# A change to a kernel

A Trainium2 kernel in raw Bass. Each change is traced through the code before it is run; then its result is given, and at the end why.

## The inputs

From the reference program:

~~~python
kernel_name = 'mk_xattn_ffn_d4_seqx_r8_2cd600'
~~~

The reference program's inputs, by name, type and shape:

~~~text
x: float32 [8, 128, 512]
ctx_4096: float32 [8, 128, 512]
mask_1x1xSxS2_ff0: float32 [1, 1, 128, 128]
L0_xattn_Wq: float32 [4096, 512]
L0_xattn_Wk: float32 [1024, 512]
L0_xattn_Wv: float32 [1024, 512]
L0_xattn_Wo: float32 [512, 4096]
L0_xattn_q_norm_w: float32 [128]
L0_xattn_k_norm_w: float32 [128]
L0_ffn_ln_w: float32 [512]
L0_ffn_gate_w: float32 [1792, 512]
L0_ffn_up_w: float32 [1792, 512]
L0_ffn_down_w: float32 [512, 1792]
L1_xattn_Wq: float32 [512, 512]
L1_xattn_Wk: float32 [512, 128]
L1_xattn_Wv: float32 [512, 128]
L1_xattn_Wo: float32 [512, 512]
L1_ffn_base_W: float32 [512, 512]
L1_ffn_router_W: float32 [8, 512]
L1_ffn_lora_A: float32 [8, 512, 16]
L1_ffn_lora_B: float32 [8, 16, 512]
L2_xattn_Wq: float32 [512, 4096]
L2_xattn_Wk: float32 [512, 512]
L2_xattn_Wv: float32 [512, 512]
L2_xattn_Wo: float32 [4096, 512]
L2_ffn_w_gate: float32 [1376, 512]
L2_ffn_w_up: float32 [1376, 512]
L2_ffn_w_down: float32 [512, 1376]
L3_xattn_Wq: float32 [512, 512]
L3_xattn_bq: float32 [512]
L3_xattn_Wk: float32 [512, 512]
L3_xattn_bk: float32 [512]
L3_ffn_W_res: float32 [16, 512]
L3_ffn_W_pre: float32 [4, 512]
L3_ffn_W_post: float32 [4, 512]
L3_ffn_H_res_base: float32 [4, 4]
L3_ffn_H_pre_base: float32 [4]
L3_ffn_H_post_base: float32 [4]
L3_ffn_gate: float32 [1]
L3_ffn_W_branch: float32 [128, 128]
~~~

## The kernel

This version passes the check below. Parts that the changes do not touch are left out, as marked.

~~~python
from contextlib import ExitStack
import numpy as np
import concourse.bass as bass
from concourse import mybir
F32 = mybir.dt.float32
F32R = mybir.dt.float32r
ALU = mybir.AluOpType
ACT = mybir.ActivationFunctionType
AX = mybir.AxisListType
P = 128
NB = 8
TOK = NB * P
D = 512
KC = D // P
HALF = TOK // 2
LN_EPS = 1e-5
RMS3_EPS = 1.1920929e-07
# ... lines 18 to 24 left out
def f32(ap):
    return ap.bitcast(F32)
def mm3(pe, out, stationary, moving, first, last):
    (sh, sl), (mh, ml) = stationary, moving
    pe.matmul(out, sh, mh, start=first, stop=False)
    pe.matmul(out, sh, ml, start=False, stop=False)
    return pe.matmul(out, sl, mh, start=False, stop=last)
class Named:
    pass
class Scope:
    def __init__(self, nc, M, ctx, prefix):
        self.nc, self.M, self.ctx, self.prefix = nc, M, ctx, prefix
        self.primed = False
    def sb(self, name, shape, dtype=F32):
        return self.ctx.enter_context(self.nc.sbuf_tensor(f"{self.prefix}_{name}", shape, dtype))
    def pair(self, name, shape):
        return self.sb(name + "_hi", shape, F32R), self.sb(name + "_lo", shape, F32R)
    def sems(self, names, primed=False, by_sync=None):
        sems = [self.nc.alloc_semaphore(name=f"{self.prefix}_{n}") for n in names.split()]
        self.M.used_semaphores.extend(sems)
        if by_sync is not None:
            by_sync.extend(sems)
        for sem in sems if primed else []:
            self.nc.gpsimd.sem_inc(sem, 1)
            self.primed = True
        return sems
# ... lines 51 to 57 left out
        self.M.joint = ExitStack()
# ... lines 59 to 63 left out
def part(pair, *index):
    return pair[0][index], pair[1][index]
def tile_of(b):
    return slice(b * P, (b + 1) * P)
def tile4(c):
    return slice(4 * c * P, 4 * (c + 1) * P)
def load_stage(nc, M, x):
    with ExitStack() as ctx:
        S = Scope(nc, M, ctx, "load")
# ... lines 73 to 79 left out
        def _(pool):
# ... lines 81 to 84 left out
            pool.affine_select(out=M.ident[:], in_=M.ident[:], compare_op=ALU.not_equal, fill=1.0,
                               base=0, pattern=[[-1, P]], channel_multiplier=1).then_inc(s.made, 1)
# ... lines 87 to 91 left out
def norm_stage(nc, M, name, rms_eps=None, feature_scale=None, load_scale=None, keep_rms=None, xn=None,
               normalize=True, turn=True, prefetch=None, context=None):
    with ExitStack() as ctx:
        S = Scope(nc, M, ctx, name)
        s = Named()
        s.stats, s.aggregated, s.pow_step, s.rstd_ready = S.sems("stats aggregated pow_step rstd_ready")
        s.normed, s.turned, s.hi_made, s.split, s.scale_loaded = S.sems("normed turned hi_made split scale_loaded")
        xn = xn if xn is not None else S.sb("xn", [P, NB, D])
        mv = S.sb("mv", [P, NB, 2])
        shifted = S.sb("shifted", [P, NB])
        rstd = S.sb("rstd", [P, NB])
        sq = S.sb("sq", [P, NB])
        rms = keep_rms if keep_rms is not None else S.sb("rms", [P, NB])
        both = S.sb("both", [P, NB])
        factor = both if rms_eps is not None and keep_rms is None else rstd
        bank = [M.bank[i] for i in range(4)]
# ... lines 108 to 122 left out
            def step(ins):
                ins.then_inc(s.pow_step, 1)
                steps[0] += 1
                pool.wait_ge(s.pow_step, steps[0])
# ... lines 127 to 210 left out
    sems = [nc.alloc_semaphore(name=f"{prefix}_{name}") for name in names.split()]
    n.stats, n.aggregated, n.pow_step, n.factor_ready, n.normed, n.turned, n.hi, n.split = sems
    M.used_semaphores.extend(sems)
    n.steps = 0
    n.base = 0
# ... lines 216 to 219 left out
    later.normed, later.turned, later.hi, later.split = n.normed, n.turned, n.hi, n.split
    later.steps = n.steps
    later.base = n.base + NB
    return later
def seam_stats(dve, M, n, b, added, value):
    dve.wait_ge(added, value)
    dve.bn_stats(M.stats[:, b, :], M.x[:, b, :]).then_inc(n.stats, 1)
    dve.wait_ge(n.stats, n.base + b + 1)
    dve.bn_aggr(M.mv[:, b, :], M.stats[:, b, :]).then_inc(n.aggregated, 1)
def seam_factors(pool, M, n, first, last, rms_eps=None):
    at = slice(first, last)
    def step(ins):
        ins.then_inc(n.pow_step, 1)
        n.steps += 1
        pool.wait_ge(n.pow_step, n.steps)
    variance, rstd, sq = M.mv[:, at, 1], M.factor[:, at], M.sq[:, at]
    pool.wait_ge(n.aggregated, n.base + last)
    step(pool.tensor_scalar(sq, variance, LN_EPS, None, ALU.add))
    if rms_eps is None:
        pool.tensor_tensor(rstd, sq, M.neg_half[:, at], ALU.pow).then_inc(n.factor_ready, last - first)
        return
    step(pool.tensor_tensor(rstd, sq, M.neg_half[:, at], ALU.pow))
    step(pool.tensor_tensor(sq, rstd, rstd, ALU.mult))
    step(pool.tensor_tensor(sq, sq, variance, ALU.mult))
# ... lines 244 to 264 stand in the diff
def seam_turn(pe, M, n, b, xn, bank):
    pe.wait_ge(n.normed, n.base + b + 1)
    for c in range(KC):
        last = pe.transpose(bank[:, tile_of(c)], xn[:, tile_of(c)], M.ident[:])
    last.then_inc(n.turned, 1)
def seam_hi(act, M, n, b, bank):
    act.wait_ge(n.turned, n.base + b + 1)
    act.activation(M.nT[0][:, :, tile_of(b)], bank.rearrange("p (c t) -> p c t", c=KC), ACT.Copy).then_inc(n.hi, 1)
def seam_lo(dve, M, n, b, bank):
    dve.wait_ge(n.hi, n.base + b + 1)
    dve.tensor_tensor(M.nT[1][:, :, tile_of(b)], bank.rearrange("p (c t) -> p c t", c=KC),
                      f32(M.nT[0][:, :, tile_of(b)]), ALU.subtract).then_inc(n.split, 1)
def attn0_stage(nc, M, A, ln_w):
# ... lines 278 to 282 left out
    with ExitStack() as ctx:
        S = Scope(nc, M, ctx, "a0")
# ... lines 285 to 290 left out
        s.kv_loaded, s.q_loaded, s.o_loaded, s.small_loaded = S.sems("kv_loaded q_loaded o_loaded small_loaded")
# ... lines 292 to 306 left out
        M.n1 = n
        s.first_hi, s.first_split, s.first_loaded, s.scale_loaded = S.sems("first_hi first_split first_loaded scale_loaded")
        M.first_split = s.first_split
# ... lines 310 to 324 left out
        probs = S.sb("probs", [P, QUAD, P])
        neg_max = S.sb("neg_max", [P, QUAD])
        sums = S.sb("sums", [P, QUAD])
        inv_sums = S.sb("inv_sums", [P, QUAD])
        pT = S.pair("pT", [P, QUAD * P])
        oT = S.pair("oT", [P, QUAD, P])
        B_Y, B_KV, B_Q, B_QT, B_PT, B_O = M.bank[0:6]
        SCORES = M.psum[:, 6:8, :].rearrange("p b (h k) -> p b h k", h=QUAD)
# ... lines 333 to 340 left out
        s.masked, s.pT_split, s.oT_split, s.y_added = S.sems("masked pT_split oT_split y_added", primed=True)
        s.kv_made, s.q_made, s.y_made = S.sems("kv_made q_made y_made", primed=True)
        block = S.joint_block()
        M.block = block
        M.attn0_made = (s.y_made, primed(GROUPS // 2 - 1, UNITS, UNITS))
        M.attn0_added = (s.y_added, primed(GROUPS // 2 - 1, UNITS, UNITS))
# ... lines 347 to 432 left out
            def step(i, u, first=False):
                score(i, u)
                if units_from(i, u) > 1:
                    project_kv(i, u + 1)
                if not first:
                    project_out(i, u - 1)
                if units_from(i, u) > 2:
                    project_q(i, u + 2, (0, 1))
                if ends(i, u):
                    pe.wait_ge(s.masked, primed(i, UNITS, u))
                    pe.wait_ge(s.v_split, primed(i, UNITS, u + 1))
                    for b, bank in enumerate(EARLY):
                        seam_turn(pe, M, n, b, raw_o[:, b], bank)
                turn_p(i, u)
                if units_from(i, u) > 1:
                    turn_kq(i, u + 1)
                if units_from(i, u) > 2:
                    project_q(i, u + 2, (2,))
                weigh_v(i, u)
                if units_from(i, u) > 2:
                    project_q(i, u + 2, (3,))
# ... lines 454 to 461 left out
        def _(act):
# ... lines 463 to 491 left out
            def step(i, u, first=False):
                act.wait_ge(s.max_ready, nth(i, UNITS, u + 1))
                for h in range(QUAD):
                    act.activation(probs[:, h, :], probs[:, h, :], ACT.Exp, bias=neg_max[:, h:h + 1],
                                   accum_out=sums[:, h:h + 1]).then_inc(s.exped, 1)
                if units_from(i, u) > 1:
                    read_kv(i, u + 1)
                if ends(i, u):
                    for b in range(2):
                        seam_hi(act, M, n, b, EARLY[b])
                act.wait_ge(s.p_turned, nth(i, UNITS, u + 1))
                act.activation(pT[0][:], B_PT[:], ACT.Copy).then_inc(s.pT_hi, 1)
                if ends(i, u):
                    for b in range(2, 4):
                        seam_hi(act, M, n, b, EARLY[b])
                if units_from(i, u) > 1:
                    read_turned(i, u + 1)
                act.wait_ge(s.pv_made, nth(i, UNITS, u + 1))
                act.activation(oT[0][:], B_O.rearrange("p (h t) -> p h t", h=QUAD), ACT.Copy).then_inc(s.oT_hi, 1)
                c = next_chunk(i, u)
                if c is not None:
                    act.wait_ge(s.first_loaded, 16)
                    act.wait_ge(s.scale_loaded, 16)
                    act.activation(M.wide[0][:, 0, tile4(c)], M.raw[:, tile4(c)], ACT.Copy,
                                   scale=ln_w[:, c:c + 1]).then_inc(s.first_hi, 1)
                k, t = u // NB + 1, u % NB
                if units_from(i, u) > NB:
                    if t in Q_STEPS:
                        hi_q(i, k, t - Q_STEPS[0])
                    if t in O_STEPS:
                        hi_o(i, k, t - O_STEPS[0])
                    if t == 0:
                        hi_kv(i, k)
                if units_from(i, u) > 2:
                    read_q(i, u + 2)
# ... lines 527 to 549 left out
            def step(i, u):
                if units_from(i, u) > 1:
                    k_factor(i, u + 1)
                if units_from(i, u) > 2:
                    q_factor(i, u + 2)
# ... lines 555 to 656 left out
def attn1_weights(nc, M, A, S):
    W = Named()
    W.raw_v = S.sb("raw_v", [P, KC, P])
    W.arena = S.sb("raw_qk", [P, 4 * KC * 2 * P])
    raw_qk = W.arena[:].rearrange("p (g c w n) -> p g c w n", g=4, c=KC, w=2)
    W.raw_o = M.raw_o[:].rearrange("p (g n) -> p g n", g=4)
    W.head_mask = S.sb("head_mask", [P, QUAD])
    W.w_q = S.pair("w_q", [P, KC, P])
    W.first = S.sb("w_vk", [P, 4 * KC * P], F32R)
    w_v_hi, w_v_lo, w_k_hi, w_k_lo = (W.first[:, tile4(i)].rearrange("p (c n) -> p c n", c=KC) for i in range(4))
    W.w_v, W.w_k = (w_v_hi, w_v_lo), (w_k_hi, w_k_lo)
    names = "v_loaded mask_loaded qk_loaded o_loaded v_hi w_split wk_hi wk_split first_wq_hi first_wq_split"
    (W.v_loaded, W.mask_loaded, W.qk_loaded, W.o_loaded, W.v_hi, W.w_split, W.wk_hi, W.wk_split, W.first_wq_hi,
     W.first_wq_split) = S.sems(names)
    HD, HEADS = 16, 8
# ... lines 672 to 713 left out
    W.q_columns, W.load, W.hi, W.lo = q_columns, load, (hi_v, hi_k, hi_q), (lo_v, lo_k, lo_q)
    return W
def ffn0_stage(nc, M, A, ln_w, W, n2):
# ... lines 717 to 721 left out
    with ExitStack() as ctx:
        S = Scope(nc, M, ctx, "f0")
# ... lines 724 to 734 left out
        xn = S.sb("xn", [P, 4, D])
        w_d = S.pair("w_d", [P, CH, D])
        hT = S.pair("hT", [P, CH, TOK])
        gated = S.sb("gated", [P, 2, HALF])
        prod = S.sb("prod", [P, 2, HALF])
        s.gu_hi, s.d_hi, s.g_made = S.sems("gu_hi d_hi g_made")
        s.gated, s.h_hi, s.h_split = S.sems("gated h_hi h_split")
        to_prime = []
        s.gu_split, s.d_split, s.multiplied, s.y_added = S.sems("gu_split d_split multiplied y_added", by_sync=to_prime)
        s.u_made, s.y_made = S.sems("u_made y_made", by_sync=to_prime)
        G, U, Y = (M.bank[1], M.bank[0]), M.bank[2:4], M.bank[4:8]
# ... lines 746 to 883 left out
def ffn1_weights(nc, M, A, S, arena, first):
    W = Named()
    MID, E = 128, 8
    W.raw_base = arena[:, 0:KC * D].rearrange("p (c n) -> p c n", c=KC)
    W.raw_b = arena[:, KC * D:KC * D + D]
    W.raw_mid = arena[:, (KC + 1) * D:(KC + 1) * D + KC * (MID + E)].rearrange("p (c n) -> p c n", c=KC)
    W.expert = S.sb("expert", [P, E])
    W.w_mid = first[:, 0:KC * 2 * (MID + E)].rearrange("p (c s n) -> p c s n", c=KC, s=2)
    names = "mid_loaded base_loaded b_loaded expert_loaded mid_hi mid_split"
    W.mid_loaded, W.base_loaded, W.b_loaded, W.expert_loaded, W.mid_hi, W.mid_split = S.sems(names)
# ... lines 894 to 898 left out
    def hi(act):
        act.wait_ge(W.mid_loaded, 16)
        act.activation(W.w_mid[:, :, 0], W.raw_mid, ACT.Copy).then_inc(W.mid_hi, 1)
    def lo(dve):
        dve.wait_ge(W.mid_hi, 1)
        dve.tensor_tensor(W.w_mid[:, :, 1], W.raw_mid, f32(W.w_mid[:, :, 0]), ALU.subtract).then_inc(W.mid_split, 1)
    W.load, W.hi, W.lo = load, hi, lo
    return W
def attn1_stage(nc, M, A, W, n, W3, n3):
# ... lines 908 to 910 left out
    HEADS = P // HD
    SCALE = HD ** -0.5
    with ExitStack() as ctx:
        S = Scope(nc, M, ctx, "a1")
# ... lines 915 to 917 left out
        xn = S.sb("xn", [P, NB, D])
        kM = tuple(t[:].rearrange("p s (i t) -> p (s i) t", t=TOK) for t in M.wide)
        probs = M.raw[:].rearrange("p (i h k) -> p i h k", i=2, h=HEADS)
# ... lines 921 to 927 left out
        pT = S.sb("pT", [P, HEADS, P])
# ... lines 929 to 941 left out
        s.q_split, s.y_made, s.y_added = S.sems("q_split y_made y_added", by_sync=to_prime)
        K_BANK, Q_BANK = M.bank[2], M.bank[3]
        PT, O, Y = M.psum[:, 4:6, :], M.bank[6], M.bank[7]
        TURNED_V = M.psum[:, 6:8, :]
        scores = M.psum[:, 0:2, :].rearrange("p j (h k) -> p j h k", k=P)
# ... lines 947 to 950 left out
        TURNED_X = [M.bank[i] for i in (4, 5, 6, 7, 3, 0, 1, 4)]
        pT_copied = (s.pT_low_copied, s.pT_high_copied)
        block = M.block
        M.attn1_made = (s.y_made, primed(LAST, NB, NB))
# ... lines 955 to 1031 left out
            def step(c, b):
                if steps_on(c, b):
                    score(c, b + 1)
                turn_p(c, b)
                if b and piece_of(c, b):
                    piece, half = piece_of(c, b)
                    project_q(c, piece, (half,))
                if b >= 2:
                    project_out(c, b - 2)
                weigh_v(c, b)
                if b:
                    turn_o(c, b - 1)
# ... lines 1044 to 1116 left out
            def step(c, b):
                t = b % NB
                if b >= 2:
                    hi_oT(c, b - 2)
                act.wait_ge(s.p_turned, nth(c, 2 * NB, 2 * b + 1))
                if b:
                    act.wait_ge(s.o_made, nth(c, NB, b))
                act.activation(pT[:, 0:QUAD], PT[:, 0].rearrange("p (h q) -> p h q", q=P),
                               ACT.Copy).then_inc(s.pT_low_copied, 1)
                if b == 0:
                    hi_k(1)
                if steps_on(c, b):
                    exps(c, b + 1, 0)
                    exps(c, b + 1, 1)
                if t == 2 or t == 6 and c is not LAST:
                    hi_q(c, piece_of(c, b)[0])
                if t == 1:
                    hi_o(c, b // NB)
                if t == 3 and c is not LAST:
                    hi_wq(c, b // NB + 1)
# ... lines 1137 to 1168 left out
            def step(c, b):
                t = b % NB
                if t == 1:
                    pool.wait_ge(s.o_hi, nth(c, 1, b // NB + 1))
                    pool.tensor_tensor(w_o[1][:], raw_o[:, bass.ds(c + b // NB, 1), :].rearrange("p j n -> p (j n)"),
                                       f32(w_o[0][:]), ALU.subtract).then_inc(s.o_split, 1)
                if t == 3 and c is not LAST:
                    j = b // NB + 1
                    for chunk in range(CHUNKS):
                        pool.wait_ge(s.wq_hi, nth(c, CHUNKS, CHUNKS * (j - 1) + chunk + 1))
                        to, of = q_columns(w_q[1], chunk, c + j)
                        pool.tensor_tensor(to, of, f32(q_columns(w_q[0], chunk, 0)[0]), ALU.subtract).then_inc(s.wq_split, 1)
# ... lines 1181 to 1220 left out
            def step(c, b):
                t = b % NB
                if b:
                    normalize_o(c, b - 1)
                if b >= 2:
                    lo_oT(c, b - 2)
                if steps_on(c, b):
                    row_max(c, b + 1, 0)
                    row_max(c, b + 1, 1)
                dve.wait_ge(s.p_turned, nth(c, 2 * NB, 2 * b + 2))
                if b:
                    dve.wait_ge(s.o_made, nth(c, NB, b))
                dve.tensor_copy(pT[:, QUAD:], PT[:, 1].rearrange("p (h q) -> p h q", q=P)).then_inc(s.pT_high_copied, 1)
                if b == 0:
                    lo_k(1)
                if b >= 2:
                    add_y(c, b - 2)
                if t == 2 or t == 6 and c is not LAST:
                    lo_q(c, piece_of(c, b)[0])
# ... lines 1240 to 1265 left out
def ffn1_stage(nc, M, A, W, n):
    E, R = 8, 16
# ... lines 1268 to 1270 left out
        S = Scope(nc, M, ctx, "f1")
        s = Named()
        raw_base, raw_b, expert = W.raw_base, W.raw_b, W.expert
        xn = M.raw_o[:].rearrange("p (b n) -> p b n", b=4)
# ... lines 1275 to 1279 left out
        logits = mid[:, :, MID:MID + E]
# ... lines 1281 to 1294 left out
        s.mid_weighted, s.turned, s.mT_hi, s.mT_split, s.y_made = S.sems("mid_weighted turned mT_hi mT_split y_made")
        [s.y_added] = S.sems("y_added")
        block = M.block
        Y = M.bank[4:8] + M.bank[0:2]
        TURNED_X = {b: M.bank[2 + b % 2] for b in range(4, NB)}
# ... lines 1300 to 1366 left out
            def step(ins):
                ins.then_inc(s.routed, 1)
                steps[0] += 1
                dve.wait_ge(s.routed, steps[0])
# ... lines 1371 to 1411 left out
            def lo(b):
                dve.wait_ge(s.mT_hi, b + 1)
                dve.tensor_tensor(mT[1][:, b % 2, :], M.bank[2 + b % 2][:, 0:P], f32(mT[0][:, b % 2, :]),
                                  ALU.subtract).then_inc(s.mT_split, 1)
# ... lines 1416 to 1422 left out
def attn2_stage(nc, M, A):
# ... lines 1424 to 1428 left out
    N = 2 * NB
# ... lines 1430 to 1432 left out
    with ExitStack() as ctx:
        S = Scope(nc, M, ctx, "a2")
# ... lines 1435 to 1459 left out
        probs = S.sb("probs", [P, QUAD, KEYS])
        neg_max = S.sb("neg_max", [P, QUAD])
        sums = S.sb("sums", [P, QUAD])
        inv_sums = S.sb("inv_sums", [P, QUAD])
        pT = tuple(t[:, 1, 2 * D:].rearrange("p (j n) -> p j n", j=2) for t in M.wide)
# ... lines 1465 to 1471 left out
        s.exped, s.pT_split, s.oT_split, s.y_added = S.sems("exped pT_split oT_split y_added", primed=True)
        s.kvp_split, s.q_made, s.y_made, s.kvp_made = S.sems("kvp_split q_made y_made kvp_made", primed=True)
        PROJ = M.bank[0:2]
        SC, PT, O, Y = M.psum[:, 2:4, :], M.psum[:, 4:6, :], M.bank[6], M.bank[7]
        block = S.block()
        scores = SC.rearrange("p j (h k) -> p (j h) k", k=KEYS)
# ... lines 1478 to 1747 left out
def context_side(nc, M, A, S):
    L3 = Named()
    SCALE = 1.0 / float(np.sqrt(D))
    first, second, third = (slice(9 + KC * i, 9 + KC * (i + 1)) for i in range(3))
    L3.w_slots = slice(9, 9 + 2 * KC)
    L3.w = (M.weights[:, first, :], M.weights[:, second, :])
    L3.combined = M.weights[:, first, :]
    L3.side = (M.weights[:, third, :], M.weights[:, second, :])
    L3.LATE = 1
    spread = M.weights[:, 21, :].rearrange("p (k n) -> p k n", k=KC)
    L3.features = [M.weights[:, slot, :] for slot in (9, 10, 11, 12, 22, 23, 0, 1)]
    L3.early_xn = [M.weights[:, slot, :] for slot in (2, 3, 4, 5)]
    L3.bias = S.sb("bias", [P, 2, KC])
    L3.bias_product = S.sb("bias_product", [P, KC])
    L3.ones = S.sb("ones", [P, P])
    L3.side_bias = S.sb("side_bias", [P, KC])
    L3.key_weights = S.sb("key_weights", [P, KC])
    L3.both_biases = S.sb("both_biases", [P, 1])
    L3.key_bias = (S.sb("key_bias", [P, HALF])[:], M.weights[:, 21, :])
# ... lines 1767 to 1770 left out
     L3.f_loaded) = S.sems(names)
    L3.ctx_loaded = (ctx_loaded, ctx_late_loaded)
# ... lines 1773 to 1778 left out
        L3.w_by_d = (M.weights[:, third, :], buffer)
        L3.cT = (M.weights[:, second, :], buffer)
# ... lines 1781 to 1849 left out
        half, c = n // KC, n % KC
# ... lines 1851 to 1865 left out
        act.activation(L3.key_bias[half], KEY_MADE, ACT.Identity, scale=SCALE,
                       bias=L3.both_biases[:]).then_inc(L3.key_copied, 1)
# ... lines 1868 to 1900 left out
def ffn2_stage(nc, M, A, L3, n6):
# ... lines 1902 to 1906 left out
    X, G, U, SG, O = range(5)
    with ExitStack() as ctx:
        S = Scope(nc, M, ctx, "f2")
        T = Named()
# ... lines 1911 to 1982 left out
        with ExitStack() as first:
# ... lines 1984 to 2101 left out
            def _(act):
                def hi(v):
                    act.wait_ge(s.turned, v + 1)
                    if v >= 2:
                        act.wait_ge(s.made, 2 * (v - 1))
                    act.activation(wT[0][:, v % 2], TURN[v % 2].rearrange("p (c n) -> p c n", c=KC),
                                   ACT.Copy).then_inc(s.w_hi, 1)
# ... lines 2109 to 2146 left out
                for u in range(UNITS):
# ... lines 2148 to 2157 left out
                    if u == C2 + 1:
# ... lines 2159 to 2161 left out
                        act.activation(gm[:, 1:2], gm[:, 1:2], ACT.Identity, scale=65536.0,
                                       bias=T.const[:, 2:3]).then_inc(s.gm_act, 1)
# ... lines 2164 to 2186 left out
            def _(dve):
                steps = [0]
                def step(ins):
                    ins.then_inc(s.param_step, 1)
                    steps[0] += 1
                    dve.wait_ge(s.param_step, steps[0])
# ... lines 2193 to 2197 left out
                def params(n, factor=None):
                    dve.wait_ge(s.top_turned, n + 1)
                    highest, lowest = both[:, n, 0:1], both[:, n, 1:2]
                    inverse, scale, limit = (q[:, n, i:i + 1] for i in range(3))
# ... lines 2202 to 2223 left out
                def lo(v):
                    dve.wait_ge(s.w_hi, v + 1)
                    dve.tensor_tensor(wT[1][:, v % 2], TURN[v % 2].rearrange("p (c n) -> p c n", c=KC),
                                      f32(wT[0][:, v % 2]), ALU.subtract).then_inc(s.w_split, 1)
# ... lines 2228 to 2235 left out
                def gated(c):
# ... lines 2237 to 2261 left out
                mean = mv[:, :, 0].unsqueeze(1).to_broadcast([P, 2, NB])
# ... lines 2263 to 2268 left out
                def normalise(b):
                    dve.tensor_scalar(xn[:, b, :], M.x[:, b, :], mv[:, b, 0:1], rstd[:, b:b + 1],
                                      ALU.subtract, ALU.mult).then_inc(s.normed, 1)
# ... lines 2272 to 2462 left out
def attn3_stage(nc, M, A, L3, n, S, W, n7):
    s = Named()
    late_xn = S.sb("xn", [P, 4, D])
    nT = S.sb("nT", [P, NB, D])
    scores = S.sb("scores", [P, 2, P])
    neg_max = S.sb("neg_max", [P, 2])
    sums = S.sb("sums", [P, 2])
    inv_sums = S.sb("inv_sums", [P, 2])
    probs = S.sb("probs", [P, 2, P])
    pT = S.sb("pT", [P, 2, P])
# ... lines 2473 to 2497 stand in the diff
            for k in range(KC):
                last = pe.matmul(SCORES[b % 2][:, 0:P], nT[:, b, tile_of(k)], G[:, k, tile_of(b % 4)],
                                 start=k == 0, stop=k == KC - 1)
# ... lines 2501 to 2535 stand in the diff
                act.wait_ge(s.turned, b - 1)
                act.wait_ge(s.inverted, b - 1)
            act.activation(probs[:, b % 2, :], scores[:, b % 2, :], ACT.Exp, bias=neg_max[:, b % 2:b % 2 + 1], scale=-1.0,
                           accum_out=sums[:, b % 2:b % 2 + 1]).then_inc(s.exped, 1)
        def copy_p(b):
# ... lines 2541 to 2550 stand in the diff
        for b in range(NB):
            if b + 2 < NB:
                copy_x(b + 2)
# ... lines 2554 to 2559 stand in the diff
            dve.wait_ge(s.scored, b + 1)
            if b == 0:
                dve.wait_ge(L3.key_copied, 2)
            if b >= 2:
                dve.wait_ge(s.exped, b - 1)
            dve.tensor_tensor_reduce(scores[:, b % 2, :], SCORES[b % 2][:, 0:P], L3.key_bias[b // 4][:, tile_of(b % 4)],
                                     -1.0, 3.0e38, ALU.add, ALU.min,
                                     accum_out=neg_max[:, b % 2:b % 2 + 1]).then_inc(s.max_ready, 1)
        def invert(b):
            dve.wait_ge(s.exped, b + 1)
            dve.reciprocal(inv_sums[:, b % 2:b % 2 + 1], sums[:, b % 2:b % 2 + 1]).then_inc(s.inverted, 1)
        def add_y(b):
            dve.wait_ge(s.inverted, b + 1)
            dve.wait_ge(s.y_made, b + 1)
            dve.scalar_tensor_tensor(out=M.x[:, b, :], in0=Y[b % 2], scalar=inv_sums[:, b % 2:b % 2 + 1],
                                     in1=M.x[:, b, :], op0=ALU.mult, op1=ALU.add).then_inc(s.y_added, 1)
            seam_stats(dve, M, n7, b, s.y_added, b + 1)
        for b in range(4):
            seam_normalise(dve, M, n, b, xn[b])
        M.add_ffn2(4)
        M.add_ffn2(5)
# ... lines 2581 to 2610 stand in the diff
        sp.dma_start(raw_w[:], A["L3_ffn_W"]).then_inc(W.w_loaded, 16)
        sp.dma_start(W.raw_b[:], A["L3_ffn_W_branch"]).then_inc(W.b_loaded, 16)
# ... lines 2613 to 2627 stand in the diff
    ACT_STREAMS = 2
    SLOTS = 4
# ... lines 2630 to 2638 stand in the diff
        scaled_E = S.sb("scaled_E", [P, NB, NS, NS])
        peak = S.sb("peak", [P, NB, NS])
# ... lines 2641 to 2647 left out
        H = S.sb("H", [P, NB, NS * NS])
        pp = S.sb("pp", [P, NB, 2, NS])
        pp_peak = S.sb("pp_peak", [P, NB, 2])
        parts = S.sb("parts", [P, NB, NS, P])
# ... lines 2652 to 2668 stand in the diff
            half.stepped, half.steps = half_steps[number], 0
            half.number, half.tiles = number, slice(number * NB // 2, (number + 1) * NB // 2)
# ... lines 2671 to 2678 stand in the diff
        def along_cols(small):
            return small[:].unsqueeze(2).to_broadcast([P, NB, NS, NS])
# ... lines 2681 to 2683 left out
        def _(sp):
            for b in range(NB):
                sp.wait_ge(s.mixed, b + 1)
                sp.dma_start(out[b], M.x[:, b, :]).then_inc(s.stored, 16)
# ... lines 2688 to 2709 stand in the diff
                    last = pe.matmul(XT[:, b, :], parts[:, b, n, :], M.ident[:], start=n == 0, stop=n == NS - 1)
            last.then_inc(s.turned, 1)
            pe.wait_ge(V.b_loaded, 16)
            pe.wait_ge(s.xT_copied, 1)
            for b in range(NB):
                last = pe.matmul(YB[:, b, :], xT[:, b, :], raw_b[:], start=True, stop=True)
            last.then_inc(s.y_made, 1)
            pe.wait_ge(s.branch_made, NB)
            for b in range(NB):
                pe.matmul(MIX[b], M.ident[:], branch[:, b].rearrange("p n c -> p (n c)"), start=True, stop=False)
            for u, (b, j) in enumerate(ACT_UNITS):
                pe.wait_ge(s.stream_made, u + 1)
                pe.matmul(MIX[b], M.ident[:], streams[:, u % SLOTS].rearrange("p n c -> p (n c)"),
# ... lines 2723 to 2734 stand in the diff
                for half in HALVES:
                    act.wait_ge(s.less_max, 2 * k + half.number + 1)
                    act.activation(E[:, half.tiles], L[:, half.tiles], ACT.Exp).then_inc(s.exped, 1)
                for half in HALVES:
                    act.wait_ge(s.summed, 2 * k + half.number + 1)
# ... lines 2740 to 2755 stand in the diff
                            last = act.activation(branch[:, b, j, :], YB[:, b, :], ACT.Copy, scale=pp[:, b, 1, j:j + 1])
                        last.then_inc(s.branch_made, 1)
# ... lines 2758 to 2763 left out
            for u, (b, j) in enumerate(ACT_UNITS):
                if u >= SLOTS:
                    act.wait_ge(s.stream_added, u - SLOTS + 1)
                for n in range(NS):
                    last = act.activation(streams[:, u % SLOTS, n, :], xn[:, b, tile_of(j)], ACT.Copy,
                                          scale=H[:, b, NS * n + j:NS * n + j + 1])
                last.then_inc(s.stream_made, 1)
        @block.vector
        def _(dve):
            steps = [0]
            def step(ins):
# ... lines 2775 to 2794 stand in the diff
            dve.tensor_tensor(pp[:], pre_post, pp_peak[:].unsqueeze(3).to_broadcast([P, NB, 2, NS]),
                              ALU.subtract).then_inc(s.pp_less, 1)
            step(dve.tensor_scalar(L[:].rearrange("p b i j -> p b (i j)"), logits[:, :, 0:NS * NS], 10.0, None, ALU.mult))
            dve.wait_ge(s.pp_exped, 1)
            step(dve.tensor_reduce(pp_peak[:], pp[:], AX.X, ALU.add))
            step(dve.reciprocal(pp_peak[:], pp_peak[:]))
            dve.tensor_tensor(pp[:], pp[:], pp_peak[:].unsqueeze(3).to_broadcast([P, NB, 2, NS]),
                              ALU.mult).then_inc(s.pp_ready, 1)
            for k in range(2):
# ... lines 2804 to 2808 left out
                for half in HALVES:
                    if k:
                        dve.wait_ge(s.stepped, half.number + 1)
# ... lines 2812 to 2828 left out
            for n, iterations in enumerate(BLOCKS):
                ends = n == len(BLOCKS) - 1
                dve.wait_ge(s.kernel_made, n + 1)
                for k in range(iterations):
# ... lines 2833 to 2852 left out
                    for half in HALVES:
                        dve.wait_ge(half.stepped, half.steps)
                        half_step(half, dve.reciprocal(by_col[:, half.tiles], col_sum[:, half.tiles]))
                for half in HALVES:
                    dve.wait_ge(half.stepped, half.steps)
# ... lines 2858 to 2862 left out
                step(dve.tensor_tensor(L[:], L[:], along_rows(log_row), ALU.add))
                dve.wait_ge(s.log_col_made, n + 1)
                dve.tensor_tensor(L[:], L[:], along_cols(log_col), ALU.add).then_inc(s.L_updated, 1)
            step(dve.tensor_tensor(scaled_E[:], E[:], along_cols(by_col), ALU.mult))
            H4 = H[:].rearrange("p b (i j) -> p b i j", j=NS)
            step(dve.scalar_tensor_tensor(out=H4, in0=scaled_E[:], scalar=gate[:], in1=along_rows(by_row),
# ... lines 2869 to 2874 stand in the diff
                        if k:
                            dve.wait_ge(s.scaled, NS * (NS - ACT_STREAMS) * b + NS * (k - 1) + n + 1)
                        x = M.x[:, b, tile_of(n)]
                        dve.scalar_tensor_tensor(out=x, in0=xn[:, b, tile_of(j)], scalar=H[:, b, NS * n + j:NS * n + j + 1],
                                                 in1=x, op0=ALU.mult, op1=ALU.add).then_inc(s.scaled, 1)
            def add_streams(b):
                dve.wait_ge(s.scaled, NS * (NS - ACT_STREAMS) * (b + 1))
                dve.wait_ge(s.stream_added, ACT_STREAMS * (b + 1))
                dve.tensor_tensor(M.x[:, b, :], M.x[:, b, :], MIX[b], ALU.add).then_inc(s.mixed, 1)
# ... lines 2884 to 2899 left out
def program(nc, A, out, stages=STAGES):
    with ExitStack() as ctx:
# ... lines 2902 to 2916 left out
        psum = ctx.enter_context(nc.psum_tensor("banks", [P, 8, 512], F32))
# ... lines 2918 to 2941 left out
        with ExitStack() as back:
            L = Scope(nc, M, back, "l3")
            M.weights = L.sb("weights", [P, 2 * C2 + 2, D])
            L3 = context_side(nc, M, A, L)
            n6 = seam_semaphores(nc, M, "n6")
            V = ffn3_weights(nc, M, A, Scope(nc, M, back, "w7"))
            L3.load_next = V.load
            ffn2_stage(nc, M, A, L3, n6)
# ... lines 2950 to 2956 stand in the diff
def column_blocks(w, n):
    k, m = w.shape
    return w.reshape(k // P, P, n, m // n).transpose(2, 1, 0, 3)
def row_blocks(w, n):
    k, m = w.shape
    return w.reshape(n, k // n // P, P, m).transpose(0, 2, 1, 3)
def lay_out(I):
# ... lines 2964 to 2993 left out
    base = np.concatenate([I["L3_ffn_H_res_base"].reshape(-1), I["L3_ffn_H_pre_base"], I["L3_ffn_H_post_base"]])
# ... lines 2995 to 3009 left out
~~~

## The check

Each version is built for the chip and then run in the instruction-level simulator with its race detector on. The run must end, and the outputs must be finite and agree with the reference within bounds. A version can fail by a data race, a semaphore race, a deadlock, NaN or inf, wrong values, a read of memory that it has not written, or a refusal by the build. The simulator fills memory that was never written with NaN and refuses most reads of bytes that still belong to an earlier tile.

## Change 1, to the kernel above

~~~diff
--- before.py
+++ after.py
@@ -244,21 +244,22 @@
     step(pool.tensor_scalar(sq, sq, rms_eps, None, ALU.add))
     step(pool.tensor_tensor(sq, sq, M.neg_half[:, at], ALU.pow))
     pool.tensor_tensor(rstd, rstd, sq, ALU.mult).then_inc(n.factor_ready, last - first)
-def seam_factors_and_rms(pool, M, n, first, last, rms_eps, rms, rms_ready):
+def last_factors(pool, M, n, first, last, rms_eps, W):
     at = slice(first, last)
     def step(ins):
         ins.then_inc(n.pow_step, 1)
         n.steps += 1
         pool.wait_ge(n.pow_step, n.steps)
-    variance, rstd, sq = M.mv[:, at, 1], M.factor[:, at], M.sq[:, at]
+    mean, variance, rstd, sq = M.mv[:, at, 0], M.mv[:, at, 1], M.factor[:, at], M.sq[:, at]
+    both, shift = W.logit_factor[:, at], W.shift[:, at]
     pool.wait_ge(n.aggregated, n.base + last)
+    step(pool.tensor_scalar(both, variance, 1.0 + rms_eps, rms_eps * LN_EPS, ALU.mult, ALU.add))
+    pool.tensor_tensor(both, both, M.neg_half[:, at], ALU.pow).then_inc(W.logit_factor_ready, last - first)
     step(pool.tensor_scalar(sq, variance, LN_EPS, None, ALU.add))
     pool.tensor_tensor(rstd, sq, M.neg_half[:, at], ALU.pow).then_inc(n.factor_ready, last - first)
+    step(pool.tensor_scalar(shift, mean, -1.0, None, ALU.mult))
     pool.wait_ge(n.factor_ready, n.base + last)
-    step(pool.tensor_tensor(sq, rstd, rstd, ALU.mult))
-    step(pool.tensor_tensor(sq, sq, variance, ALU.mult))
-    step(pool.tensor_scalar(sq, sq, rms_eps, None, ALU.add))
-    pool.tensor_tensor(rms[:, at], sq, M.neg_half[:, at], ALU.pow).then_inc(rms_ready, last - first)
+    pool.tensor_tensor(shift, shift, rstd, ALU.mult).then_inc(W.shift_ready, last - first)
 def seam_normalise(dve, M, n, b, xn):
     dve.wait_ge(n.factor_ready, n.base + b + 1)
     dve.tensor_scalar(xn, M.x[:, b, :], M.mv[:, b, 0:1], M.factor[:, b:b + 1], ALU.subtract, ALU.mult).then_inc(n.normed, 1)
@@ -2473,25 +2474,29 @@
     s.scored, s.max_ready = S.sems("scored max_ready")
     s.exped, s.inverted, s.turned, s.pT_copied = S.sems("exped inverted turned pT_copied")
     s.y_made, s.y_added = S.sems("y_made y_added")
+    s.new_turned, s.new_copied, W.logits_made = S.sems("new_turned new_copied logits_made")
     block = M.block
-    TURNED_X, Y, SCORES, PT = M.bank[2:4], M.bank[4:6], M.bank[6:8], M.bank[0:2]
+    N = W.w.shape[2]
+    TURNED_X = [M.bank[3 if b == 1 else 2] for b in range(NB)]
+    NEW_TURNED, SCORES, PT, Y = M.bank[3], M.bank[4:6], M.bank[6][:, 0:P], (M.bank[7], M.bank[0])
+    W.logits = M.bank[1][:, 0:NB * N]
     xn = L3.early_xn + [late_xn[:, b, :] for b in range(4)]
     @block.gpsimd
     def _(pool):
-        seam_factors_and_rms(pool, M, n7, 0, 4, RMS3_EPS, W.rms, W.rms_ready)
-        seam_factors_and_rms(pool, M, n7, 4, NB, RMS3_EPS, W.rms, W.rms_ready)
+        for first, last in ((0, 4), (4, NB - 1), (NB - 1, NB)):
+            last_factors(pool, M, n7, first, last, RMS3_EPS, W)
     @block.tensor
     def _(pe):
         def turn_x(b):
             if b < 2:
                 pe.wait_ge(M.ffn2_added, b + 1)
             else:
-                pe.wait_ge(n.hi, n.base + b - 1)
-            seam_turn(pe, M, n, b, xn[b], TURNED_X[b % 2])
+                pe.wait_ge(n.hi, n.base + (1 if b == 2 else b))
+            seam_turn(pe, M, n, b, xn[b], TURNED_X[b])
         def score(b):
             pe.wait_ge(n.hi, n.base + b + 1)
             if b < 2:
-                pe.wait_ge(M.ffn2_added, 4 + b + 1)
+                pe.wait_ge(M.ffn2_added, 2 + b + 1)
             else:
                 pe.wait_ge(s.max_ready, b - 1)
             G = L3.side[b // 4]
@@ -2501,35 +2506,62 @@
             last.then_inc(s.scored, 1)
         def turn_p(b):
             pe.wait_ge(s.exped, b + 1)
-            if b >= 2:
-                pe.wait_ge(s.pT_copied, b - 1)
-            pe.transpose(PT[b % 2][:, 0:P], probs[:, b % 2, :], M.ident[:]).then_inc(s.turned, 1)
+            if b == 0:
+                pe.wait_ge(M.ffn2_added, 5)
+            else:
+                pe.wait_ge(s.pT_copied, b)
+            pe.transpose(PT, probs[:, b % 2, :], M.ident[:]).then_inc(s.turned, 1)
         def weigh(b):
             if b == 0:
                 pe.wait_ge(L3.f_loaded, 16 * NB)
             pe.wait_ge(s.pT_copied, b + 1)
             if b < 2:
-                pe.wait_ge(M.ffn2_added, 2 + b + 1)
+                pe.wait_ge(M.ffn2_added, 5 + b + 1)
             else:
                 pe.wait_ge(s.y_added, b - 1)
             pe.matmul(Y[b % 2], pT[:, b % 2], L3.features[b], start=True, stop=True).then_inc(s.y_made, 1)
+        def turn_new(b):
+            pe.wait_ge(s.y_added, b + 1)
+            if b == 0:
+                pe.wait_ge(n.hi, n.base + 2)
+            else:
+                pe.wait_ge(s.new_copied, b)
+            for c in range(KC):
+                last = pe.transpose(NEW_TURNED[:, tile_of(c)], M.x[:, b, tile_of(c)], M.ident[:])
+            last.then_inc(s.new_turned, 1)
+        def logits(b):
+            if b == 0:
+                pe.wait_ge(W.w_centred, 1)
+            pe.wait_ge(s.new_copied, b + 1)
+            for k in range(KC):
+                last = pe.matmul(W.logits[:, b * N:(b + 1) * N], nT[:, b, tile_of(k)], W.w[:, k, :],
+                                 start=k == 0, stop=k == KC - 1)
+            last.then_inc(W.logits_made, 1)
         turn_x(0)
         turn_x(1)
         score(0)
         for b in range(NB):
             if b + 2 < NB:
                 turn_x(b + 2)
-            if b == 0:
-                pe.wait_ge(M.ffn2_added, NB)
             turn_p(b)
             if b + 1 < NB:
                 score(b + 1)
             weigh(b)
+            if b == 0:
+                pe.wait_ge(M.ffn2_added, NB)
+                W.sum_weights(pe, L3.ones, W.logits)
+            if b >= 1:
+                turn_new(b - 1)
+            if b >= 2:
+                logits(b - 2)
+        logits(NB - 2)
+        turn_new(NB - 1)
+        logits(NB - 1)
     @block.scalar
     def _(act):
         def copy_x(b):
             act.wait_ge(n.turned, n.base + b + 1)
-            act.activation(nT[:, b, :], TURNED_X[b % 2], ACT.Copy).then_inc(n.hi, 1)
+            act.activation(nT[:, b, :], TURNED_X[b], ACT.Copy).then_inc(n.hi, 1)
         def exps(b):
             act.wait_ge(s.max_ready, b + 1)
             if b >= 2:
@@ -2541,10 +2573,12 @@
             act.wait_ge(s.turned, b + 1)
             if b >= 2:
                 act.wait_ge(s.y_made, b - 1)
-            act.activation(pT[:, b % 2, :], PT[b % 2][:, 0:P], ACT.Copy).then_inc(s.pT_copied, 1)
+            act.activation(pT[:, b % 2, :], PT, ACT.Copy).then_inc(s.pT_copied, 1)
+        def copy_new(b):
+            act.wait_ge(s.new_turned, b + 1)
+            act.activation(nT[:, b, :], NEW_TURNED, ACT.Copy).then_inc(s.new_copied, 1)
         W.open_gate(act)
         act.preload_act_table_set("natural_log_exp_and_others")
-        W.hi(act)
         copy_x(0)
         copy_x(1)
         exps(0)
@@ -2554,6 +2588,9 @@
             copy_p(b)
             if b + 1 < NB:
                 exps(b + 1)
+            if b >= 1:
+                copy_new(b - 1)
+        copy_new(NB - 1)
     @block.vector
     def _(dve):
         def row_max(b):
@@ -2581,30 +2618,30 @@
         row_max(0)
         M.add_ffn2(6)
         M.add_ffn2(7)
-        W.lo(dve)
         for b in range(NB):
-            if b + 4 < NB:
-                seam_normalise(dve, M, n, b + 4, xn[b + 4])
             if b + 1 < NB:
                 row_max(b + 1)
             invert(b)
             add_y(b)
-            if b in (6, 7):
-                for t in (2 * b - 12, 2 * b - 11):
-                    seam_normalise(dve, M, n7, t, W.xn[:, t, :])
+            if b + 4 < NB:
+                seam_normalise(dve, M, n, b + 4, xn[b + 4])
+            if b == 0:
+                W.centre(dve)
 def ffn3_weights(nc, M, A, S):
     NS = 4
     N = NS * NS + 2 * NS
     W = Named()
-    W.rms = S.sb("rms", [P, NB])
+    W.logit_factor = S.sb("logit_factor", [P, NB])
+    W.shift = S.sb("shift", [P, NB])
     raw_w = S.sb("raw_w", [P, KC, N])
     W.raw_b = S.sb("raw_b", [P, P])
     W.base = S.sb("base", [P, N])
     W.gate = S.sb("gate", [P, 1])
     W.eye = S.sb("eye", [P, NS * NS])
-    W.w = S.pair("w", [P, KC, N])
-    names = "w_loaded b_loaded small_loaded gated w_hi w_split rms_ready"
-    W.w_loaded, W.b_loaded, W.small_loaded, W.gated, W.w_hi, W.w_split, W.rms_ready = S.sems(names)
+    W.w = S.sb("w", [P, KC, N])
+    names = "w_loaded b_loaded small_loaded gated w_summed w_centred logit_factor_ready shift_ready"
+    (W.w_loaded, W.b_loaded, W.small_loaded, W.gated, W.w_summed, W.w_centred, W.logit_factor_ready,
+     W.shift_ready) = S.sems(names)
     def load(sp):
         for t, name in ((W.gate, "L3_ffn_gate"), (W.base, "L3_ffn_base"), (W.eye, "eye")):
             sp.dma_start(t[:], A[name]).then_inc(W.small_loaded, 16)
@@ -2613,15 +2650,19 @@
     def open_gate(act):
         act.wait_ge(W.small_loaded, 48)
         act.activation(W.gate[:], W.gate[:], ACT.Sigmoid).then_inc(W.gated, 1)
-    def hi(act):
-        act.wait_ge(W.w_loaded, 16)
-        act.activation(W.w[0][:], raw_w[:], ACT.Copy).then_inc(W.w_hi, 1)
-    def lo(dve):
-        dve.wait_ge(W.w_hi, 1)
-        dve.tensor_tensor(W.w[1][:], raw_w[:], f32(W.w[0][:]), ALU.subtract).then_inc(W.w_split, 1)
-    W.load, W.open_gate, W.hi, W.lo = load, open_gate, hi, lo
+    def sum_weights(pe, ones, bank):
+        W.sums = bank[:, 0:N]
+        pe.wait_ge(W.w_loaded, 16)
+        for k in range(KC):
+            last = pe.matmul(W.sums, ones[:], raw_w[:, k, :], start=k == 0, stop=k == KC - 1)
+        last.then_inc(W.w_summed, 1)
+    def centre(dve):
+        dve.wait_ge(W.w_summed, 1)
+        dve.scalar_tensor_tensor(out=W.w[:], in0=W.sums.unsqueeze(1).to_broadcast([P, KC, N]), scalar=-1.0 / D,
+                                 in1=raw_w[:], op0=ALU.mult, op1=ALU.add).then_inc(W.w_centred, 1)
+    W.load, W.open_gate, W.sum_weights, W.centre = load, open_gate, sum_weights, centre
     return W
-def ffn3_stage(nc, M, A, out, V, seam):
+def ffn3_stage(nc, M, A, out, V):
     NS = 4
     W = NS * NS + 2 * NS
     BLOCKS = (17, 16, 16)
@@ -2630,9 +2671,8 @@
     with ExitStack() as ctx:
         S = Scope(nc, M, ctx, "f3")
         s = Named()
-        xn, rms, raw_b, base, gate, eye, w = V.xn, V.rms, V.raw_b, V.base, V.gate, V.eye, V.w
+        xn, raw_b, base, gate, eye = V.xn, V.raw_b, V.base, V.gate, V.eye
         keep = S.sb("keep", [P, 1])
-        logits_T = S.sb("logits_T", [W, TOK])
         logits = S.sb("logits", [P, NB, W])
         L = S.sb("L", [P, NB, NS, NS])
         E = S.sb("E", [P, NB, NS, NS])
@@ -2652,17 +2692,16 @@
         branch = S.sb("branch", [P, NB, NS, P])
         xT = S.sb("xT", [P, NB, P])
         streams = S.sb("streams", [P, SLOTS, NS, P])
-        s.logits_made, s.small = S.sems("logits_made small")
+        s.small, s.normed = S.sems("small normed")
         s.pp_less, s.pp_exped, s.less_max, s.exped = S.sems("pp_less pp_exped less_max exped")
         s.summed, s.logged, s.part_made, s.turned = S.sems("summed logged part_made turned")
         s.xT_copied, s.y_made, s.branch_made = S.sems("xT_copied y_made branch_made")
         s.pp_ready, s.H_ready, s.stored = S.sems("pp_ready H_ready stored")
         s.mixed, s.stream_made, s.stream_added = S.sems("mixed stream_made stream_added")
         [s.scaled] = S.sems("scaled")
-        s.peaked, s.logits_copied, s.logits_turned, s.stepped = S.sems("peaked logits_copied logits_turned stepped")
+        s.peaked, s.stepped = S.sems("peaked stepped")
         s.kernel_made, s.vectors_made = S.sems("kernel_made vectors_made")
         s.log_row_made, s.log_col_made, s.L_updated = S.sems("log_row_made log_col_made L_updated")
-        LOG_T = M.bank[5:7]
         HALVES = (Named(), Named())
         half_steps = S.sems("low_tiles_stepped high_tiles_stepped")
         for number, half in enumerate(HALVES):
@@ -2671,8 +2710,7 @@
         ACT_UNITS = [(b, j) for b in range(NB) for j in range(ACT_STREAMS)]
         MIX = M.bank
         block = M.block
-        TURNED_X = [M.bank[i] for i in (2, 3, 6, 7, 4, 1, 2, 3)]
-        LOG, YB = M.bank[0], M.psum[:, 1:3, :].rearrange("p a (b n) -> p (a b) n", n=P)
+        YB = M.psum[:, 1:3, :].rearrange("p a (b n) -> p (a b) n", n=P)
         XT = M.psum[:, 3:5, :].rearrange("p a (b n) -> p (a b) n", n=P)
         def along_rows(small):
             return small[:].unsqueeze(3).to_broadcast([P, NB, NS, NS])
@@ -2688,22 +2726,6 @@
             sp.wait_ge(s.stored, 16 * NB)
         @block.tensor
         def _(pe):
-            for b in range(NB):
-                if b >= 6:
-                    pe.wait_ge(seam.split, b - 5)
-                seam_turn(pe, M, seam, b, xn[:, b, :], TURNED_X[b])
-            pe.wait_ge(V.w_split, 1)
-            for half in range(2):
-                pe.wait_ge(seam.split, NB // 2 * (half + 1))
-                for k in range(KC):
-                    last = mm3(pe, LOG_T[half][0:W, :], part(w, slice(None), k),
-                               part(M.nT, slice(None), k, slice(half * HALF, (half + 1) * HALF)), k == 0, k == KC - 1)
-                last.then_inc(s.logits_made, 1)
-            for b in range(NB):
-                if b % 4 == 0:
-                    pe.wait_ge(s.logits_copied, b // 4 + 1)
-                last = pe.transpose(LOG[:, b * W:(b + 1) * W], logits_T[:, tile_of(b)], M.ident[0:W, 0:W])
-            last.then_inc(s.logits_turned, 1)
             for b in range(NB):
                 pe.wait_ge(s.part_made, b + 1)
                 for n in range(NS):
@@ -2723,12 +2745,12 @@
                           start=False, stop=j == ACT_STREAMS - 1).then_inc(s.stream_added, 1)
         @block.scalar
         def _(act):
-            for b in range(NB):
-                seam_hi(act, M, seam, b, TURNED_X[b])
-            for half in range(2):
-                act.wait_ge(s.logits_made, half + 1)
-                act.activation(logits_T[:, half * HALF:(half + 1) * HALF], LOG_T[half][0:W, :],
-                               ACT.Copy).then_inc(s.logits_copied, 1)
+            def normalise(b):
+                act.wait_ge(V.shift_ready, b + 1)
+                act.activation(xn[:, b, :], M.x[:, b, :], ACT.Identity, scale=M.factor[:, b:b + 1],
+                               bias=V.shift[:, b:b + 1]).then_inc(s.normed, 1)
+            for b in range(4):
+                normalise(b)
             act.wait_ge(s.pp_less, 1)
             act.activation(pp[:], pp[:], ACT.Exp).then_inc(s.pp_exped, 1)
             for k in range(2):
@@ -2740,16 +2762,20 @@
                     act.activation(total[:, half.tiles], total[:, half.tiles], ACT.Ln).then_inc(s.logged, 1)
             act.wait_ge(s.stepped, 4)
             act.activation(E[:], L[:], ACT.Exp).then_inc(s.kernel_made, 1)
+            for b in range(4, NB):
+                normalise(b)
             act.wait_ge(s.pp_ready, 1)
             for n in range(len(BLOCKS) - 1):
                 if n == 0:
                     for b in range(NB):
+                        act.wait_ge(s.normed, b + 1)
                         for j in range(NS):
                             last = act.activation(parts[:, b, j, :], xn[:, b, tile_of(j)], ACT.Copy,
                                                   scale=pp[:, b, 0, j:j + 1])
                         last.then_inc(s.part_made, 1)
                     act.wait_ge(s.turned, 1)
                     act.activation(xT[:], XT, ACT.Copy).then_inc(s.xT_copied, 1)
+                if n == 1:
                     act.wait_ge(s.y_made, 1)
                     for b in range(NB):
                         for j in range(NS):
@@ -2775,20 +2801,14 @@
                 ins.then_inc(s.small, 1)
                 steps[0] += 1
                 dve.wait_ge(s.small, steps[0])
-            for b in range(4):
-                seam_lo(dve, M, seam, b, TURNED_X[b])
-            for b in range(4, NB):
-                seam_normalise(dve, M, seam, b, xn[:, b, :])
-            for b in range(4, NB):
-                seam_lo(dve, M, seam, b, TURNED_X[b])
             dve.wait_ge(V.small_loaded, 48)
             dve.wait_ge(V.gated, 1)
             step(dve.tensor_scalar(keep[:], gate[:], -1.0, 1.0, ALU.mult, ALU.add))
             step(dve.tensor_scalar(eye[:], eye[:], keep[:], None, ALU.mult))
-            dve.wait_ge(s.logits_turned, 1)
-            dve.wait_ge(V.rms_ready, NB)
-            step(dve.tensor_tensor(logits[:], LOG[:, 0:NB * W].rearrange("p (b n) -> p b n", n=W),
-                                   rms[:].unsqueeze(2).to_broadcast([P, NB, W]), ALU.mult))
+            dve.wait_ge(V.logits_made, NB)
+            dve.wait_ge(V.logit_factor_ready, NB)
+            step(dve.tensor_tensor(logits[:], V.logits.rearrange("p (b n) -> p b n", n=W),
+                                   V.logit_factor[:].unsqueeze(2).to_broadcast([P, NB, W]), ALU.mult))
             step(dve.tensor_tensor(logits[:], logits[:], base[:].unsqueeze(1).to_broadcast([P, NB, W]), ALU.add))
             pre_post = logits[:, :, NS * NS:W].rearrange("p b (k n) -> p b k n", n=NS)
             step(dve.tensor_reduce(pp_peak[:], pre_post, AX.X, ALU.max))
@@ -2869,6 +2889,7 @@
                                           op0=ALU.mult, op1=ALU.mult))
             dve.tensor_tensor(H[:], H[:], eye[:].unsqueeze(1).to_broadcast([P, NB, NS * NS]), ALU.add).then_inc(s.H_ready, 1)
             dve.wait_ge(s.H_ready, 1)
+            dve.wait_ge(s.normed, NB)
             def scale_streams(b):
                 for k, j in enumerate(range(ACT_STREAMS, NS)):
                     for n in range(NS):
@@ -2950,7 +2971,7 @@
             n7 = next_seam(n6)
             V.xn = Scope(nc, M, back, "n7").sb("xn", [P, NB, D])
             attn3_stage(nc, M, A, L3, n6, Scope(nc, M, back, "a3"), V, n7)
-            ffn3_stage(nc, M, A, out, V, n7)
+            ffn3_stage(nc, M, A, out, V)
             M.joint.close()
 def kc_major(w):
     return w.reshape(-1, P, w.shape[1]).transpose(1, 0, 2)
~~~

### Trace

1. The hunks, in order.
- `seam_factors_and_rms` becomes `last_factors`: gpsimd writes `W.logit_factor`, `M.factor` and `W.shift`, raising `logit_factor_ready`, `factor_ready` and `shift_ready`.
- attn3 setup: new `new_turned`, `new_copied` and `logits_made`. TURNED_X uses bank 3 for tile 1 and bank 2 otherwise, NEW_TURNED bank 3, SCORES banks 4 and 5, PT bank 6, Y banks 7 and 0, logits bank 1.
- PE: changed `ffn2_added` waits; new `turn_new`, `logits` and `sum_weights`.
- ACT: `copy_new`, and no `W.hi`.
- DVE: normalise of `b + 4` moves after `add_y(b)`; `W.centre` is added; the n7 normalises go.
- ffn3_weights: `w` becomes one F32 tensor; `sum_weights` and `centre` are added.
- ffn3: the PE logits and transposes go; ACT normalises `xn` and raises `s.normed`; the branch moves to `n == 1`; DVE reads `V.logits`.
- The `ffn3_stage` call loses its seam.

2. Is the algebra of `last_factors` right? The LayerNorm output has mean square v/(v+LN_EPS). Its rstd times the RMS factor is (v + rms_eps·(v+LN_EPS))^-½. The code forms `variance * (1.0 + rms_eps) + rms_eps * LN_EPS`, then pow −½, which is equal. The shift is −mean·rstd, so `scale*x + shift` is (x−mean)·rstd. The logits use raw x against `raw_w` minus its column mean, and Σx(w−w̄) = Σ(x−μ)w. The old per-tile `rms` multiply is therefore replaced consistently.

3. Do gpsimd reads follow their writes? `both` is written through `step`, which waits `pow_step`, and the pow comes after. `sq` is likewise stepped before rstd's pow. `shift` is stepped, and rstd is covered by `pool.wait_ge(n.factor_ready, n.base + last)`. The groups (0,4), (4,7), (7,8) add 4, 3, 1 to each ready semaphore, so the totals are 8. Every increment of `logit_factor_ready` and `shift_ready` shown is by gpsimd.

4. Can the pool overwrite `M.factor` while n6 still reads it? Group (0,4) waits n7 aggregated 4, raised after `add_y(3)`; tiles 0–3 were normalised before the loop. Group (4,7) waits aggregated 7; tiles 4–6 were normalised in DVE trips 0–2. Tile 7 is normalised in trip 3 and its factor is written after trip 7. `mv[:, b+4]` is rewritten only at trip b+4, behind `seam_stats`' wait on `n.stats`, raised by a `bn_stats` that DVE issues after that read. This holds.

5. Which ffn2 result does each bank release? The old waits pair add 0,1 with banks 2,3; adds 2,3 with 4,5; adds 4,5 with 6,7; adds 6,7 with 0,1. New SCORES banks 4 and 5 wait `2 + b + 1`: 3 and 4. PT bank 6 waits 5. Y banks 7 and 0 wait `5 + b + 1`: 6 and 7. Bank 1 waits 8 before `sum_weights`. Each matches. The earlier ffn2 bank users lie in left-out lines.

6. Is TURNED_X safe with bank 2 reused from tile 2? turn_x(2) waits `n.hi` base+1, so copy_x(0) is done. turn_x(3) waits base+3, copy_x(2). turn_x(7) waits base+7, copy_x(6). Bank 3 goes from tile 1 to turn_new(0), which waits base+2, copy_x(1). Later turn_new(b) waits `new_copied` b. Closed.

7. Does `copy_new` overwrite `nT[:, b]` before score(b) has read it? copy_new(b) waits `new_turned` b+1, raised by turn_new(b) after score(b) on PE. The Trainium skill's TensorE page states that matmuls complete in program order, so score(b) has finished. logits(b) then waits `new_copied` b+1.

8. Bank 1: sums take columns 0:24 and logits columns 0:192. Could logits(0) overwrite sums while DVE reads them? logits(0) waits `w_centred` 1, raised by the reading instruction. Each tile's group (k = 0..3) finishes before the next starts, so clearing the written bits over the bank loses no open sum. That agrees with the PSUM page of the Trainium skill.

9. The single PT: turn_p(b) waits `pT_copied` b for b ≥ 1, so ACT has left bank 6. Y: weigh(b) waits `y_added` b−1 for b ≥ 2. score(b) waits `max_ready` b−1. No unordered pair in a bank remains here.

10. Deadlock, trip 0. PE: turn_x(2), turn_p(0), score(1), weigh(0), then `ffn2_added` 8 and sums. DVE has issued adds 6 and 7 before its loop; add_y(0) needs weigh(0) only; `centre` follows and waits `w_summed`. Adds 6 and 7 do not depend on this loop as printed.

11. Middle trip b = 4. PE turn_x(6) needs normalise(6), DVE trip 2. turn_p(4) needs exps(4), ACT trip 3. score(5) needs copy_x(5), ACT trip 3, and max_ready 4. weigh(4) needs copy_p(4) and y_added 3. turn_new(3) needs y_added 4, DVE trip 3, and new_copied 3, ACT trip 3. logits(2) needs the same count 3. ACT's copy_new(3) comes after exps(5), which needs row_max(5) from DVE trip 4, which needs score(5), already issued. No cycle.

12. Last trip b = 7. turn_new(6), then logits(5) on new_copied 6. Then logits(6) needs copy_new(6) in ACT trip 7. turn_new(7) waits y_added 8 and new_copied 7; logits(7) waits new_copied 8 from the final copy_new(7). `logits_made` reaches 8, as the DVE wait requires.

13. Operands: `centre` has one PSUM input broadcast over KC and one SBUF input, within the VectorE rule. ones, raw_w, nT and w are all F32; the output is 24 columns on 128 partitions. `raw_w` is covered for PE by `w_loaded` 16 and for DVE through `w_summed`. The fill of `L3.ones` is in left-out lines. Identity takes `[P,1]` scale and bias, which the ScalarE page allows.

14. ffn3 `xn`: does any reader precede ACT's writes? parts wait `s.normed` b+1, DVE streams wait `s.normed` 8, and ACT streams come later on the queue that waited all eight. `M.x` is rewritten by scale_streams only after `normed` 8 and `logits_made` 8, which also covers turn_new's reads. normalise(b) waits `shift_ready`, which follows n7 stats on the finished tile.

15. ffn3 banks after the removed PE block: XT uses banks 3 and 4. PE already passed new_copied 8 and y_added 8, so ACT and DVE have left both. YB uses banks 1 and 2; PE reaches it through xT_copied, behind `pp_ready`, which DVE raises after its logits read.

16. Moving the branch to `n == 1`: `y_made` depends on xT_copied from n = 0. The printed DVE waits (`kernel_made`, `log_col_made`) need nothing from `branch_made`; PE's MIX waits it once, with 8 increments. With `len(BLOCKS) - 1` = 2, trip n = 1 exists. normalise(4..7) before `pp_ready` needs pool only, and pool needs only attn3's DVE work.

17. Space shrinks: `logits_T` and one half of `w` go, while two 32-byte columns replace `rms`. The riskiest new access is copy_new writing `nT[:, b]` over score's operand, closed by `act.wait_ge(s.new_turned, b + 1)`. The remaining doubt lies in the unseen ffn2 bank uses and the fill of `ones`. No printed line leads to a failure, so the forecast is that this version runs to the end and agrees.

Verdict before the run: it passes the check (chance of passing: 82 in 100).

### Result

The version passed the check. It also gave the right result on a Trainium2 chip.

## Why change 1 passed

A near version failed with a data race:

~~~text
PsumBankConflict: PSUM bank conflict (core 0): DVE READ(banks) and the earlier PE WRITE(banks) both use PSUM bank 4, partitions 0-31, and nothing orders them: the earlier instruction is PE instruction #11194 and engine DVE is only synchronized with PE instructions through #11190.
Prior Instruction I-15729 :  PE Matmult out=[dt.float32@banks_set+2304:[[4096, 128], [1, 24]]] in=[dt.float32@w7_raw_w_set+72:[[96, 128], [1, 24]], dt.float32@l3_ones_set:[[128, 128], [1, 128]]] start_tensor_calc=False stop_tensor_calc=True tile_size=(128, 128) tile_position=(0, 0)  update:S[w7_w_summed]++1
[cut]
~~~

From that version to this one (the hunks that bear on the fault; 7 others are left out):

~~~diff
--- before.py
+++ after.py
@@ -2478,8 +2478,7 @@
     block = M.block
     N = W.w.shape[2]
-    TURNED_X, Y, NEW_TURNED = M.bank[2:4], M.bank[6:8], M.bank[0:2]
-    SCORES = [M.bank[4][:, tile_of(i)] for i in range(2)]
-    PT = [M.bank[5][:, tile_of(i)] for i in range(2)]
-    SUMS, W.logits = M.bank[4][:, 2 * P:], M.bank[5][:, 2 * P:2 * P + NB * N]
+    TURNED_X = [M.bank[3 if b == 1 else 2] for b in range(NB)]
+    NEW_TURNED, SCORES, PT, Y = M.bank[3], M.bank[4:6], M.bank[6][:, 0:P], (M.bank[7], M.bank[0])
+    W.logits = M.bank[1][:, 0:NB * N]
     xn = L3.early_xn + [late_xn[:, b, :] for b in range(4)]
     @block.gpsimd
@@ -2542,5 +2541,4 @@
         turn_x(1)
         score(0)
-        W.sum_weights(pe, L3.ones, SUMS)
         for b in range(NB):
             if b + 2 < NB:
@@ -2550,4 +2548,7 @@
                 score(b + 1)
             weigh(b)
+            if b == 0:
+                pe.wait_ge(M.ffn2_added, NB)
+                W.sum_weights(pe, L3.ones, W.logits)
             if b >= 1:
                 turn_new(b - 1)
@@ -2618,5 +2619,4 @@
         M.add_ffn2(6)
         M.add_ffn2(7)
-        W.centre(dve)
         for b in range(NB):
             if b + 1 < NB:
@@ -2626,4 +2626,6 @@
             if b + 4 < NB:
                 seam_normalise(dve, M, n, b + 4, xn[b + 4])
+            if b == 0:
+                W.centre(dve)
 def ffn3_weights(nc, M, A, S):
     NS = 4
~~~

The easiest break was two engines meeting in one PSUM bank. In the near version `SCORES` and `SUMS = M.bank[4][:, 2 * P:]` shared bank 4, and PE ran `W.sum_weights(pe, L3.ones, SUMS)` straight after `score(0)`.

The message fits: element 2304 is 4·512 + 256, so the write at `banks_set+2304` lies in bank 4, and its update is `w7_w_summed`. DVE was synchronised only through #11190, likely the last matmul of `score(0)`; four sum matmuls follow, ending at #11194. The DVE read is likely `row_max(0)`, which waits `scored` 1. Other columns do not help: the PSUM page and the message both count by bank and 32-partition quadrant, and both accesses use partitions 0-31.

Here `SCORES` is `M.bank[4:6]`, one bank per parity, with `max_ready` before reuse. Sums and logits sit alone in bank 1. `pe.wait_ge(M.ffn2_added, NB)` precedes the sums. `pe.wait_ge(W.w_centred, 1)` keeps `logits(0)` off the bank until DVE has read the sums, and DVE reads logits only at `logits_made` 8. Bank 6 passes from PE to ACT by `turned` and back by `pT_copied`. The near version also packed `PT` and `W.logits` into bank 5; the message shown does not say whether that pair conflicts.

The trace in hindsight. Steps 5, 8 and 9 decided it: bank releases, the `w_centred` wait on bank 1, and the single `PT` handed over by `pT_copied`. Recounted: `ffn2_added` 3 and 4 for banks 4 and 5, 5 for bank 6, 6 and 7 for banks 7 and 0, 8 for bank 1; eight groups of 24 give 192 columns. 

Step 17 called `copy_new` the riskiest access; the near version's failure points to bank sharing, which steps 8 and 9 had already closed. Step 5 inferred releases from the old waits, with the ffn2 bank users left out, and step 13 left the fill of `L3.ones` open. The simulator pass settles both for the check, and the chip run gave the right result.

To carry over. When a change repacks PSUM, list for each bank every PE write and every DVE or ACT read, and find a semaphore between each pair even where their columns are disjoint; a reader's wait on one matmul does not cover a later matmul into the same bank.
